# A change to a kernel

A Trainium2 kernel in Tile for eight cores. Each change is traced through the code before it is run; then its result is given, and at the end why.

## The reference

~~~python
import numpy as np
import jax
import jax.numpy as jnp
def _softmax(x, axis=-1):
    return jax.nn.softmax(x, axis=axis)
def _gelu(x):
    return jax.nn.gelu(x, approximate=True)
def _silu(x):
    return jax.nn.silu(x)
def _sigmoid(x):
    return jax.nn.sigmoid(x)
def _layernorm(x, axis=-1, eps=1e-05):
    m = jnp.mean(x, axis=axis, keepdims=True)
    v = jnp.var(x, axis=axis, keepdims=True)
    return (x - m) / jnp.sqrt(v + eps)
def _scatter_add(tgt, idx, src, axis=0):
    return tgt.at[idx].add(src)
def _segment_sum(src, seg, n):
    return jax.ops.segment_sum(src, seg, n)
kernel_name = 'mk_recurrent_d1_jaxref_r8_1aa4d4'
def setup_float32(seed: int=0):
    np.random.seed(seed)
    _w = jnp.asarray
    def _L0_attn_setup():
        import jax, jax.numpy as jnp
        import numpy as np
        DIM = 128
        DIM_HEADS = 128
        HEADS = 8
        DHEAD = DIM_HEADS // HEADS
        EPS = 1e-06
        def _l2norm(t, axis=-1):
            n = jnp.sqrt(jnp.sum(t * t, axis=axis, keepdims=True))
            return t / jnp.maximum(n, 1e-12)
        key = jax.random.key(0)
        k1, k2, k3 = jax.random.split(key, 3)
        x = jax.random.normal(k1, (8, 512, DIM), dtype=jnp.float32)
        norm_weight = jnp.ones((DIM,), dtype=jnp.float32)
        w_qkv = jax.random.normal(k2, (3 * DIM_HEADS, DIM), dtype=jnp.float32) * (1.0 / np.sqrt(DIM))
        temperature = jnp.zeros((HEADS, 1, 1), dtype=jnp.float32)
        w_out = jax.random.normal(k3, (DIM, DIM_HEADS), dtype=jnp.float32) * (1.0 / np.sqrt(DIM_HEADS))
        return {'x': x, 'norm_weight': norm_weight, 'w_qkv': w_qkv, 'temperature': temperature, 'w_out': w_out}
    _L0_attn_in = _L0_attn_setup()
    def _L0_ffn_setup():
        import jax, jax.numpy as jnp
        import numpy as np
        B, S, D, E, F = (2, 256, 128, 8, 512)
        key = jax.random.key(0)
        ks = jax.random.split(key, 4)
        return {'hidden_states': jax.random.normal(ks[0], (B, S, D), dtype=jnp.float32), 'Wr': jax.random.normal(ks[1], (D, E), dtype=jnp.float32) * (1.0 / np.sqrt(D)), 'W1': jax.random.normal(ks[2], (E, D, F), dtype=jnp.float32) * (1.0 / np.sqrt(D)), 'b1': jnp.zeros((E, F), dtype=jnp.float32), 'W2': jax.random.normal(ks[3], (E, F, D), dtype=jnp.float32) * (1.0 / np.sqrt(F)), 'b2': jnp.zeros((E, D), dtype=jnp.float32)}
    _L0_ffn_in = _L0_ffn_setup()
    _d = {'L0_attn_x': _L0_attn_in['x'], 'L0_attn_norm_weight': _L0_attn_in['norm_weight'], 'L0_attn_w_qkv': _L0_attn_in['w_qkv'], 'L0_attn_temperature': _L0_attn_in['temperature'], 'L0_attn_w_out': _L0_attn_in['w_out'], 'L0_ffn_Wr': _L0_ffn_in['Wr'], 'L0_ffn_W1': _L0_ffn_in['W1'], 'L0_ffn_b1': _L0_ffn_in['b1'], 'L0_ffn_W2': _L0_ffn_in['W2'], 'L0_ffn_b2': _L0_ffn_in['b2']}
    _x0 = _d['L0_attn_x']
    _d['L0_attn_x'] = jax.random.normal(jax.random.fold_in(jax.random.key(0), 1), (2, 1024, 128), dtype=_x0.dtype)
    del _x0
    return _d
def reference_float32(L0_attn_x, L0_attn_norm_weight, L0_attn_w_qkv, L0_attn_temperature, L0_attn_w_out, L0_ffn_Wr, L0_ffn_W1, L0_ffn_b1, L0_ffn_W2, L0_ffn_b2):
    def _L0_attn_ref(x, norm_weight, w_qkv, temperature, w_out):
        import jax, jax.numpy as jnp
        import numpy as np
        DIM = 128
        DIM_HEADS = 128
        HEADS = 8
        DHEAD = DIM_HEADS // HEADS
        EPS = 1e-06
        def _l2norm(t, axis=-1):
            n = jnp.sqrt(jnp.sum(t * t, axis=axis, keepdims=True))
            return t / jnp.maximum(n, 1e-12)
        b, n, _ = x.shape
        ms = jnp.mean(x * x, axis=-1, keepdims=True)
        xn = x * jax.lax.rsqrt(ms + EPS) * norm_weight
        qkv = jnp.einsum('bnc,oc->bno', xn, w_qkv)
        qkv = qkv.reshape(b, n, 3, HEADS, DHEAD).transpose(2, 0, 3, 4, 1)
        q, k, v = (qkv[0], qkv[1], qkv[2])
        q = _l2norm(q)
        k = _l2norm(k)
        q = q * jnp.exp(temperature)
        sim = jnp.einsum('bhin,bhjn->bhij', q, k)
        attn = jax.nn.softmax(sim, axis=-1)
        out = jnp.einsum('bhij,bhjn->bhin', attn, v)
        out = out.transpose(0, 3, 1, 2).reshape(b, n, HEADS * DHEAD)
        return jnp.einsum('bnc,oc->bno', out, w_out)
    def _L0_ffn_ref(hidden_states, Wr, W1, b1, W2, b2):
        import jax, jax.numpy as jnp
        import numpy as np
        B, S, D, E, F = (2, 256, 128, 8, 512)
        b, s, d = hidden_states.shape
        e = Wr.shape[1]
        x = hidden_states.reshape(b * s, d)
        router_logits = x @ Wr
        router_probs = jax.nn.softmax(router_logits, axis=-1)
        expert_idx = jnp.argmax(router_probs, axis=-1)
        p_max = jnp.max(router_probs, axis=-1, keepdims=True)
        def expert_mlp(w1, bb1, w2, bb2):
            h = jax.nn.gelu(x @ w1 + bb1, approximate=False)
            return h @ w2 + bb2
        outs = jax.vmap(expert_mlp)(W1, b1, W2, b2)
        onehot = jax.nn.one_hot(expert_idx, e, dtype=x.dtype)
        next_states = jnp.einsum('te,etd->td', onehot, outs)
        out = p_max * next_states
        return out.reshape(b, s, d)
    x = L0_attn_x
    xn = _layernorm(x, axis=-1)
    s = _L0_attn_ref(xn, L0_attn_norm_weight, L0_attn_w_qkv, L0_attn_temperature, L0_attn_w_out)
    g = _silu(_L0_ffn_ref(xn, L0_ffn_Wr, L0_ffn_W1, L0_ffn_b1, L0_ffn_W2, L0_ffn_b2))
    x = x + s * g
    return x
_drawn_inputs = setup_float32
def setup_float32(seed=0):
    import zlib
    import numpy as np
    out = dict(_drawn_inputs(seed))
    spreads = {'L0_attn_norm_weight': (1.0, 0.6),
     'L0_attn_temperature': (0.0, 2.0),
     'L0_ffn_b1': (0.0, 0.8),
     'L0_ffn_b2': (0.0, 0.8)}
    factors = {}
    for name, (base, spread) in spreads.items():
        noise = np.random.default_rng([zlib.crc32(name.encode()), seed]).standard_normal(out[name].shape)
        drawn = base * np.exp(spread * noise) if base else spread * noise
        out[name] = jnp.asarray(drawn.astype(out[name].dtype))
    for name, factor in factors.items():
        out[name] = (out[name] * factor).astype(out[name].dtype)
    return out
def setup_inputs():
    return {k: jnp.asarray(v).astype(jnp.bfloat16) for k, v in setup_float32(0).items()}
def reference(**inputs):
    out = reference_float32(**{k: v.astype(jnp.float32) for k, v in inputs.items()})
    return jax.tree.map(lambda v: v.astype(jnp.bfloat16), out)
~~~

## The kernel

This version passes the check below.

~~~python
from contextlib import ExitStack
from concourse import bass, mybir
from concourse.libnrt import get_dma_mask_from_physical, logical_to_physical_core_id, PhysicalAddress
F32 = mybir.dt.float32
F16 = mybir.dt.float16
BF = mybir.dt.bfloat16
I32 = mybir.dt.int32
ACT = mybir.ActivationFunctionType
ALU = mybir.AluOpType
AX = mybir.AxisListType
ENG = mybir.EngineType
NE, FF, D, C = 8, 512, 128, 64
NS = NE * C
def input_shard_spec():
    return {"L0_attn_x": ("core_a", ("core_b", "hbm"), None)}
def kernel(tc, ins, outs):
    nc = tc.nc
    x, out = ins["L0_attn_x"], outs[0]
    wr, w1, w2 = ins["L0_ffn_Wr"], ins["L0_ffn_W1"], ins["L0_ffn_W2"]
    b1, b2 = ins["L0_ffn_b1"], ins["L0_ffn_b2"]
    wqkv, wout = ins["L0_attn_w_qkv"], ins["L0_attn_w_out"]
    nw, temp = ins["L0_attn_norm_weight"], ins["L0_attn_temperature"]
    V, S, G, T = nc.vector, nc.scalar, nc.gpsimd, nc.tensor
    with (
        tc.sbuf_pool(name="wk", bufs=1) as wk,
        tc.psum_pool(name="ps", bufs=8) as psp,
        tc.manual_schedule(engines={ENG.PE, ENG.Activation, ENG.DVE, ENG.Pool, ENG.SP}),
    ):
        def mm(o, l, r, **k):
            k.setdefault("start", True)
            k.setdefault("stop", True)
            T.matmul(o, lhsT=l, rhs=r, **k)
        def psum(shape, dt, name):
            return psp.tile(shape, dt, name=name, tag="ps")
        def sb(shape, dt, name):
            return wk.tile(shape, dt, name=name)
        x_sb = sb([128, 2, D], BF, "x_sb")
        wr_sb = sb([128, NE], BF, "wr_sb")
        wq_sb = sb([128, 3, D], BF, "wq_sb")
        wo_sb = sb([64, 2, D], BF, "wo_sb")
        b1w = sb([16, FF], BF, "b1w")
        b2r = sb([NE, D], BF, "b2r")
        nw_sb = sb([128, 1], BF, "nw_sb")
        tp_sb = sb([128, 1], BF, "tp_sb")
        w1_sb = [sb([128, 2, FF], BF, f"w1_{k}") for k in range(4)]
        w2_sb = [sb([128, 2, 4, D], BF, f"w2_{k}") for k in range(4)]
        nc.sync.dma_start(out=x_sb[:], in_=x.rearrange("o (p j) d -> p (o j) d", j=2))
        nc.sync.dma_start(out=wr_sb[:], in_=wr[:, :])
        nc.sync.dma_start(out=wq_sb[:], in_=wqkv.rearrange("(p t) c -> p t c", t=3))
        b1v = b1[:, :]
        for k in range(4):
            nc.sync.dma_start(out=w1_sb[k][:], in_=w1[2 * k:2 * k + 2].rearrange("e d f -> d e f"))
            if k == 0:
                nc.sync.dma_start(out=b1w[:, 0:FF - 1], in_=bass.AP(tensor=b1v.tensor, offset=b1v.offset,
                                                                   ap=[[1, 2], [FF, NE], [1, FF - 1]]))
            if k == 1:
                tv = temp[:, :, 0]
                nc.sync.dma_start(out=tp_sb[:], in_=bass.AP(tensor=tv.tensor, offset=tv.offset, ap=[[1, 8], [0, 16], [1, 1]]))
        nc.sync.dma_start(out=wo_sb[:], in_=wout.rearrange("(p t) c -> p t c", t=2))
        nc.sync.dma_start(out=b2r[:], in_=b2[:, :])
        for k in range(2):
            nc.sync.dma_start(out=w2_sb[k][:], in_=w2[2 * k:2 * k + 2].rearrange("e (p c) d -> p e c d", c=4))
        NP = 34
        gall = sb([128, 8, NP], F32, "gall")
        every = sb([128, 8, 2 * D], BF, "every")
        ident = sb([128, 128], BF, "ident")
        ones = sb([128, 128], BF, "ones")
        nones = sb([128, 128], BF, "nones")
        cm = sb([128, 128], BF, "cm")
        tri = sb([128, 128], BF, "tri")
        eps = sb([128, 2], F32, "eps")
        ee = sb([128, 1], F32, "ee")
        ev = sb([128, 2], F32, "ev")
        ncap = sb([1, 1], F32, "ncap")
        G.dma_start(out=nw_sb[:], in_=nw.rearrange("(p o) -> p o", o=1))
        V.memset(ident[:], 1.0)
        V.memset(eps[:, 0:1], 1e-5)
        V.memset(eps[:, 1:2], 1e-11)
        V.memset(tri[:], -1.0)
        V.memset(cm[:], 1.0 / 128.0)
        V.memset(ones[:], 1.0)
        V.memset(nones[:], -1.0)
        V.memset(ee[:], 2.718281828459045)
        V.memset(ev[:], -0.5)
        V.memset(ncap[:], -float(C))
        V.memset(every[:, 1:8, :], 0.0)
        pid = V.partition_id()
        bsel = V.snap(pid - pid % 4).with_bounds(min_val=0, max_val=4)
        warm = sb([1, 2], F32, "warm")
        S.activation(warm[:, 0:1], eps[0:1, 0:1], ACT.Sqrt)
        G.affine_select(out=ident[:], in_=ident[:], compare_op=ALU.is_equal, fill=0.0, base=0,
                        pattern=[[-1, 128]], channel_multiplier=1)
        base = sb([1, 2, NE], BF, "base")
        G.iota(base[:], pattern=[[0, 2], [-256, NE]], base=2048, channel_multiplier=0, allow_small_or_imprecise_dtypes=True)
        G.affine_select(out=tri[:], in_=tri[:], compare_op=ALU.is_ge, fill=0.0, base=-1,
                        pattern=[[1, 128]], channel_multiplier=-1)
        ion = sb([128, NE, C], F16, "ion")
        G.iota(ion[:], pattern=[[-256, NE], [-1, C]], base=2048, channel_multiplier=0, allow_small_or_imprecise_dtypes=True)
        eb = sb([16, 2, 2, 4, C], BF, "eb")
        def fill_eb(fn, h):
            for q in range(2):
                i0 = 8 * q + 4 * h
                fn(eb[:, h, q], ident[0:16, i0:i0 + 4].rearrange("a (b o) -> a b o", o=1).broadcast_to([16, 4, C]))
        fill_eb(S.copy, 0)
        bl8 = sb([128, 8], BF, "bl8")
        G.memset(bl8[:], 1.0)
        G.affine_select(out=bl8[:], in_=bl8[:], compare_op=ALU.is_ge, fill=0.0, base=0,
                        pattern=[[-16, 8]], channel_multiplier=1)
        G.affine_select(out=bl8[:], in_=bl8[:], compare_op=ALU.is_ge, fill=0.0, base=15,
                        pattern=[[16, 8]], channel_multiplier=-1)
        first_exchange = ExitStack()
        cc = first_exchange.enter_context(tc.collective(replica_groups=[list(range(8))], shared_outs=[gall[:]], sems=1))
        nwf = sb([128, 1], F32, "nwf")
        G.tensor_copy(nwf[:], nw_sb[:])
        fill_eb(G.tensor_copy, 1)
        st = sb([128, 2, 6], F32, "st")
        mv = sb([128, 2, 2], F32, "mv")
        mean, var = mv[:, :, 0], mv[:, :, 1]
        pp = psum([128, 2, NE], F32, "p_p")
        pxT = psum([128, 256], BF, "p_xT")
        pw = psum([128, NE], F32, "p_w")
        for j in range(2):
            T.transpose(pxT[:, j * 128:(j + 1) * 128], x_sb[:, j, :], ident[:])
            V.bn_stats(st[:, j, :], x_sb[:, j, :])
        mm(pw[:], cm[:], wr_sb[:])
        mm(pp[:], ones[0:1, :], base[:], stop=False)
        xT = sb([128, 256], BF, "xT")
        S.copy(xT[:], pxT[:])
        wrc = sb([128, 2, NE], BF, "wrc")
        wrf = sb([128, NE], F32, "wrf")
        xc = sb([128, 2, D], BF, "xc")
        V.bn_aggr(mv[:, 0, :], st[:, 0, :])
        V.tensor_tensor(wrc[:, 0, :], wr_sb[:], pw[:], ALU.subtract)
        V.bn_aggr(mv[:, 1, :], st[:, 1, :])
        V.tensor_tensor(wrf[:], wr_sb[:], pw[:], ALU.subtract)
        V.tensor_scalar(xc[:, 0, :], x_sb[:, 0, :], mv[:, 0, 0:1], None, ALU.subtract)
        V.tensor_tensor(wrc[:, 1, :], wrf[:], wrc[:, 0, :], ALU.subtract)
        V.tensor_scalar(xc[:, 1, :], x_sb[:, 1, :], mv[:, 1, 0:1], None, ALU.subtract)
        pwT = psum([128, 3, D], BF, "p_wT")
        for t in range(3):
            T.transpose(pwT[:, t, :], wq_sb[:, t, :], ident[:])
        pl = psum([128, 2, NE], F32, "p_l")
        for j in range(2):
            for i in range(2):
                mm(pl[:, j, :], xT[:, j * 128:(j + 1) * 128], wrc[:, i, :], start=i == 0, stop=i == 1)
        pxc = psum([128, 256], BF, "p_xcT")
        for j in range(2):
            T.transpose(pxc[:, j * 128:(j + 1) * 128], xc[:, j, :], ident[:])
        sd = sb([128, 2, 2], F32, "sd")
        S.activation(sd[:, 0, :], var, ACT.Sqrt, bias=eps[:, 0:1])
        S.activation(sd[:, 1, :], var, ACT.Sqrt, bias=eps[:, 1:2], scale=1.0 + 1e-6)
        wT = sb([128, 3 * D], BF, "wT")
        wTv = wT[:].rearrange("c (p t) -> c t p", t=3)
        S.mul(wTv[:, :, 0:86], pwT[:, :, 0:86], nwf[:])
        xcT = sb([128, 256], BF, "xcT")
        S.copy(xcT[:], pxc[:])
        lc = sb([128, 2, NE], F32, "lc")
        S.copy(lc[:], pl[:])
        mx = sb([128, 2, 1], F32, "mx")
        V.reduce_max(mx[:, :, 0], pl[:], axis=AX.X)
        rs = sb([128, 2, 2], F32, "rs")
        V.reciprocal(rs[:], sd[:])
        mask = sb([128, 2, NE], BF, "mask")
        V.tensor_tensor(mask[:], pl[:], mx[:].broadcast_to([128, 2, NE]), ALU.is_equal)
        mm(pp[:], tri[:], mask[:], start=False, stop=False)
        mm(pp[:, 1, :], nones[:], mask[:, 0, :], start=False)
        pct = psum([1, NE], F32, "p_ct")
        for j in range(2):
            mm(pct[:], ones[:, 0:1], mask[:, j, :], start=j == 0, stop=j == 1)
        xn = sb([128, 2, D], BF, "xn")
        for j in range(2):
            V.tensor_scalar(xn[:, j, :], xc[:, j, :], rs[:, 0, j:j + 1], None, ALU.mult)
        over = sb([1, NE], F32, "over")
        flag = sb([1, 1], F32, "flag")
        S.activation(over[:], pct[:], ACT.Relu, bias=ncap[:], accum_out=flag[:])
        cd = sb([128, 2, NE], F32, "cd")
        code = sb([128, 2], F32, "code")
        for j in range(2):
            V.tensor_tensor_reduce(out=cd[:, j, :], in0=pp[:, j, :], in1=mask[:, j, :], scale=1.0, scalar=0.0,
                                   op0=ALU.mult, op1=ALU.max, accum_out=code[:, j:j + 1])
        def bank(ph, h, cp):
            mm(ph[:], b1w[:, 2 * cp:FF - 1:4], eb[:, h], stop=False)
        phs = {}
        pqk = [psum([128, 2 * D], F32, f"p_qk{j}") for j in range(2)]
        qk = sb([128, 2, 2, D], BF, "qk")
        for j in range(2):
            mm(pqk[j][:], xcT[:, j * 128:(j + 1) * 128], wT[:, 0:2 * D])
            S.mul(qk[:, j].rearrange("p t c -> p (t c)"), pqk[j][:], rs[:, 1, j:j + 1])
        phs[0, 0] = psum([128, 2, 256], F32, "ph00")
        bank(phs[0, 0], 0, 0)
        S.mul(wTv[:, :, 86:128], pwT[:, :, 86:128], nwf[:])
        S.activation(warm[:, 1:2], eps[0:1, 0:1], ACT.Gelu)
        oh = sb([128, 2, NS], BF, "oh")
        ionf = ion[:].rearrange("p e c -> p (e c)")
        def one_hot(h, j):
            s = slice(h * 256, h * 256 + 256)
            V.tensor_scalar(oh[:, j, s], ionf[:, s], code[:, j:j + 1], None, ALU.is_equal)
        sq = sb([128, 2, 2, D], BF, "sq")
        one_hot(0, 0)
        one_hot(0, 1)
        one_hot(1, 0)
        for j in range(2):
            V.tensor_mul(sq[:, j], qk[:, j], qk[:, j])
        one_hot(1, 1)
        own = sb([128, 2, 1], F32, "own")
        far = sb([128, 2, 16], F32, "far")
        onb = sb([128, 2, 16], F32, "onb")
        G.tensor_tensor(own[:, :, 0], bl8[:, 0:2], bl8[:, 2:4], ALU.add)
        G.tensor_tensor(own[:, :, 0], own[:, :, 0], bl8[:, 4:6], ALU.add)
        G.tensor_tensor(own[:, :, 0], own[:, :, 0], bl8[:, 6:8], ALU.add)
        G.tensor_scalar(far[:], own[:].broadcast_to([128, 2, 16]), 1e14, -1e14, ALU.mult, ALU.add)
        G.tensor_scalar(onb[:], own[:].broadcast_to([128, 2, 16]), -1e30, 1e30, ALU.mult, ALU.add)
        G.tensor_scalar(onb[:], onb[:], 1.0, None, ALU.max)
        ly = sb([128, 2, NE], F32, "ly")
        for j in range(2):
            G.tensor_scalar(ly[:, j, :], lc[:, j, :], mx[:, j, :], rs[:, 0, j:j + 1], ALU.subtract, ALU.mult)
        tpf = sb([128, 1], F32, "tpf")
        G.tensor_copy(tpf[:], tp_sb[:])
        et = sb([128, 1], F32, "et")
        G.tensor_tensor(et[:], ee[:], tpf[:], ALU.pow)
        def gather(ps, o_, h):
            for j in range(2):
                mm(ps[:], xn[:, j, :], o_[:, j, h * 256:(h + 1) * 256], start=j == 0, stop=j == 1)
        psel = [psum([128, 256], F32, f"p_sel{h}") for h in range(2)]
        gather(psel[0], oh, 0)
        pS = psum([128, 32], F32, "p_s")
        pN = psum([128, 2], F32, "p_n")
        for j in range(2):
            for g in range(4):
                s = slice(32 * g, 32 * g + 32)
                mm(pS[s, :], qk[:, j, 0, s], qk[:, j, 1, s], start=j == 0, stop=j == 1)
        for t in range(2):
            for j in range(2):
                mm(pN[:, t:t + 1], sq[:, j, t, :], ones[:, 0:1], start=j == 0, stop=j == 1)
        gather(psel[1], oh, 1)
        pay = sb([128, NP], F32, "pay")
        V.tensor_tensor(pay[:, 0:32], pS[:], far[:].rearrange("p b j -> p (b j)"), ALU.add)
        V.tensor_copy(pay[:, 32:34], pN[:])
        inc = cc.remote_dma_broadcast_einops(gall[:], pay[:], remote_sem=cc.sems[0], repeat="R p f -> S p R f")
        V.tensor_copy(w2_sb[2][0:1, 0, 0, 0:1], pay[0:1, 0:1])
        nc.sync.dma_start(out=w2_sb[2][:], in_=w2[4:6].rearrange("e (p c) d -> p e c d", c=4))
        for h in range(2):
            nc.sync.dma_start(out=w2_sb[3][:, h], in_=w2[6 + h].rearrange("(p c) d -> p c d", c=4))
        xs = sb([128, NS], BF, "xs")
        for h in range(2):
            V.tensor_copy(xs[:, h * 256:h * 256 + 256], psel[h][:])
        accd = sb([128, 2, D], BF, "accd")
        G.memset(accd[:], 0.0)
        cc.wait_inc(cc.sems[0], inc, acquire=[gall[:]])
        first_exchange.close()
        th = sb([128, 2, NE], F32, "th")
        S.activation(th[:], ly[:], ACT.Tanh, scale=0.5)
        ht = sb([128, 2, 4, 256], BF, "ht")
        def up(ph, ht_, xs_, h, cp):
            for q in range(2):
                c = 2 * cp + q
                for e in range(4 * h, 4 * h + 4):
                    s = slice((e - 4 * h) * C, (e - 4 * h) * C + C)
                    mm(ph[:, q, s], w1_sb[e // 2][:, e % 2, c::4], xs_[:, e * C:e * C + C], start=False,
                       stop=q == 1 and e % 4 == 3)
            S.activation(ht_[:, h, 2 * cp:2 * cp + 2, :], ph[:], ACT.Gelu)
        def transposed(po_, o_, q):
            for k in range(2):
                for j in range(2):
                    T.transpose(po_[:, k, j, :], o_[:, j, (2 * q + k) * 128:(2 * q + k + 1) * 128], ident[:])
        oht = sb([128, 4, 2, 128], BF, "oht")
        vT = sb([128, 256], BF, "vT")
        woT = sb([128, D], BF, "woT")
        poh = [psum([128, 2, 2, 128], BF, f"p_oh{q}") for q in range(2)]
        transposed(poh[0], oh, 0)
        V.tensor_copy(oht[:, 0:2], poh[0][:])
        up(phs[0, 0], ht, xs, 0, 0)
        phs[0, 1] = psum([128, 2, 256], F32, "ph01")
        bank(phs[0, 1], 0, 1)
        up(phs[0, 1], ht, xs, 0, 1)
        phs[1, 0] = psum([128, 2, 256], F32, "ph10")
        bank(phs[1, 0], 1, 0)
        up(phs[1, 0], ht, xs, 1, 0)
        phs[1, 1] = psum([128, 2, 256], F32, "ph11")
        bank(phs[1, 1], 1, 1)
        up(phs[1, 1], ht, xs, 1, 1)
        pv = psum([128, 256], F32, "p_v")
        mm(pv[:], wT[:, 2 * D:3 * D], xcT[:])
        pwo = psum([128, 2, 64], BF, "p_wo")
        for t in range(2):
            T.transpose(pwo[:, t, :], wo_sb[:, t, :], ident[0:64, 0:64])
        transposed(poh[1], oh, 1)
        dn = sb([128, 2, NE], F32, "dn")
        ex = sb([128, 2, NE], F32, "ex")
        pm = sb([128, 2], F32, "pm")
        cf = sb([128, 2], F32, "cf")
        V.tensor_scalar(dn[:], th[:], -1.0, 1.0, ALU.mult, ALU.add)
        V.reciprocal(dn[:], dn[:])
        V.scalar_tensor_tensor(ex[:], th[:], 1.0, dn[:], ALU.add, ALU.mult)
        V.reduce_sum(pm[:], ex[:], axis=AX.X)
        gs = sb([128, NP], F32, "gs")
        n2 = sb([128, 2], F32, "n2")
        rn = sb([128, 2], F32, "rn")
        V.reduce_sum(gs[:, 32:34], gall[:, bass.ds(bsel, 4), 32:34].rearrange("p r f -> p f r"), axis=AX.X)
        V.tensor_scalar(n2[:], gs[:, 32:34], 1e-24, None, ALU.max)
        G.tensor_tensor(rn[:], n2[:], ev[:], ALU.pow)
        V.reduce_sum(gs[:, 0:32], gall[:, bass.ds(bsel, 4), 0:32].rearrange("p r f -> p f r"), axis=AX.X)
        V.reciprocal(pm[:], pm[:])
        hp = sb([128, 2], F32, "hp")
        V.tensor_scalar(hp[:], pm[:], 0.5, None, ALU.mult)
        V.tensor_tensor(cf[:], hp[:], rs[:, 1, :], ALU.mult)
        V.tensor_copy(vT[:], pv[:])
        V.tensor_copy(woT[:].rearrange("c (p t) -> c t p", t=2), pwo[:])
        rk = sb([128, 32], F32, "rk")
        V.transpose(rk[:], rn[:, 1:2].broadcast_to([128, 32]))
        rq = sb([128, 1], F32, "rq")
        V.tensor_scalar(rq[:], rn[:, 0:1], et[:], 0.5, ALU.mult, ALU.mult)
        sim = sb([128, 32], F32, "sim")
        smx = sb([128, 2], F32, "smx")
        V.tensor_tensor_reduce(out=sim[:], in0=gs[:, 0:32], in1=rk[:], scale=rq[:], scalar=-3e38, op0=ALU.mult,
                               op1=ALU.max, accum_out=smx[:, 0:1])
        V.tensor_scalar(smx[:, 1:2], smx[:, 0:1], -1.0, None, ALU.mult)
        tt = sb([128, 32], F32, "tt")
        S.activation(tt[:], sim[:], ACT.Tanh, bias=smx[:, 1:2])
        V.tensor_copy(oht[:, 2:4], poh[1][:])
        dd = sb([128, 32], F32, "dd")
        V.scalar_tensor_tensor(dd[:], tt[:], -1.0, onb[:].rearrange("p b j -> p (b j)"), ALU.mult, ALU.add)
        V.reciprocal(dd[:], dd[:])
        ex2 = sb([128, 32], F32, "ex2")
        sm = sb([128, 1], F32, "sm")
        V.scalar_tensor_tensor(ex2[:], tt[:], 1.0, dd[:], ALU.add, ALU.mult, accum_out=sm[:])
        V.reciprocal(sm[:], sm[:])
        at = sb([128, 32], BF, "at")
        V.tensor_scalar(at[:], ex2[:], sm[:], None, ALU.mult)
        y = sb([128, 4, D], BF, "y")
        def down(po, ht_, k):
            mm(po[:], eb[0:8, k // 2, 0, (2 * k) % 4:(2 * k) % 4 + 2].rearrange("a b c -> a (b c)"), b2r[:], stop=False)
            for c in range(4):
                for h in range(2):
                    s = (2 * k + h) % 4 * C
                    mm(po[h * 64:h * 64 + 64, :], ht_[:, k // 2, c, s:s + C], w2_sb[k][:, h, c, :], start=False, stop=c == 3)
        po = []
        acc = []
        for k in range(4):
            po.append(psum([128, D], F32, f"po{k}"))
            down(po[k], ht, k)
            S.copy(y[:, k, :], po[k][:])
        acc = [psum([128, D], F32, f"acc{j}") for j in range(2)]
        for j in range(2):
            mm(acc[j][:], ident[:], accd[:, j, :], stop=False)
        for k in range(3):
            for j in range(2):
                mm(acc[j][:], oht[:, k, j, :], y[:, k, :], start=False, stop=False)
        p1 = psum([128, 128], F32, "p_t1")
        for g in range(4):
            s = slice(32 * g, 32 * g + 32)
            mm(p1[s, :], at[s, :], woT[s, :])
        t1 = sb([128, 128], BF, "t1")
        V.tensor_copy(t1[:], p1[:])
        for j in range(2):
            mm(acc[j][:], oht[:, 3, j, :], y[:, 3, :], start=False)
        p3 = [psum([128, D], F32, f"p_so{j}") for j in range(2)]
        for j in range(2):
            mm(p3[j][:], vT[:, j * 128:(j + 1) * 128], t1[:])
        tz = sb([128, 2, D], F32, "tz")
        g = sb([128, 2, D], F32, "g")
        o = sb([128, 2, D], BF, "o")
        for j in range(2):
            S.activation(tz[:, j, :], acc[j][:], ACT.Tanh, scale=hp[:, j:j + 1])
        for j in range(2):
            V.scalar_tensor_tensor(tz[:, j, :], tz[:, j, :], 1.0, acc[j][:], ALU.add, ALU.mult)
        for j in range(2):
            V.scalar_tensor_tensor(g[:, j, :], p3[j][:], cf[:, j:j + 1], tz[:, j, :], ALU.mult, ALU.mult)
        for j in range(2):
            V.tensor_add(o[:, j, :], g[:, j, :], x_sb[:, j, :])
        of = o[:].rearrange("p j d -> p (j d)")
        ov = out.rearrange("b t d -> (b t d)").rearrange("(r p f) -> p r f", r=8, p=128)
        nc.sync.dma_start(out=ov[:, 0, :], in_=of)
        with tc.collective(replica_groups=[list(range(8))], shared_outs=[every[:]], sems=2) as cc:
            for arm in tc.SwitchCoreId([ENG.Pool], n=128):
                lg = arm.logical
                first, r = lg - lg % 8, lg % 8
                def phys(q):
                    return logical_to_physical_core_id(first + q, arm.node_id_4, trn_type="TRN2")
                if r:
                    pa = PhysicalAddress.from_phys(phys(0), node_id=arm.node_id_4)
                    cc.remote_dma(every[:, r, :], of, remote_sem=cc.sems[r // 4], pid=pa.pnc, routing_id=pa.rid,
                                  dma_engine_mask=get_dma_mask_from_physical(phys(r), phys(0)))
                else:
                    cc.wait_entry_barrier(synchronizes=[every[:]])
                    for half in range(2):
                        n = sum(bin(get_dma_mask_from_physical(phys(q), phys(0))).count("1")
                                for q in range(max(1, half * 4), half * 4 + 4))
                        cc.wait_inc(cc.sems[half], n, acquire=[every[:, half * 4:half * 4 + 4, :]])
        nc.sync.dma_start(out=ov[:, 1:4, :], in_=every[:, 1:4, :])
        nc.sync.dma_start(out=ov[:, 4:8, :], in_=every[:, 4:8, :])
~~~

## The check

Each version is built for the chip and then run in the instruction-level simulator with its race detector on. The run must end, and the outputs must be finite and agree with the reference within bounds. A version can fail by a data race, a semaphore race, a deadlock, NaN or inf, wrong values, a read of memory that it has not written, or a refusal by the build. The simulator fills memory that was never written with NaN and refuses most reads of bytes that still belong to an earlier tile. Tile gives a tile its slot at its first write; tiles of one tag take their slots in the order in which the code first writes them, while other ready work may be reordered; a deadlock over slots is found when the kernel is built.

## Change 1, to the kernel above

~~~diff
--- before.py
+++ after.py
@@ -38,8 +38,8 @@
         wr_sb = sb([128, NE], BF, "wr_sb")
         wq_sb = sb([128, 3, D], BF, "wq_sb")
         wo_sb = sb([64, 2, D], BF, "wo_sb")
-        b1w = sb([16, FF], BF, "b1w")
-        b2r = sb([NE, D], BF, "b2r")
+        b1w = sb([128, FF], BF, "b1w")
+        b2r = sb([128, D], BF, "b2r")
         nw_sb = sb([128, 1], BF, "nw_sb")
         tp_sb = sb([128, 1], BF, "tp_sb")
         w1_sb = [sb([128, 2, FF], BF, f"w1_{k}") for k in range(4)]
@@ -47,17 +47,15 @@
         nc.sync.dma_start(out=x_sb[:], in_=x.rearrange("o (p j) d -> p (o j) d", j=2))
         nc.sync.dma_start(out=wr_sb[:], in_=wr[:, :])
         nc.sync.dma_start(out=wq_sb[:], in_=wqkv.rearrange("(p t) c -> p t c", t=3))
-        b1v = b1[:, :]
         for k in range(4):
             nc.sync.dma_start(out=w1_sb[k][:], in_=w1[2 * k:2 * k + 2].rearrange("e d f -> d e f"))
-            if k == 0:
-                nc.sync.dma_start(out=b1w[:, 0:FF - 1], in_=bass.AP(tensor=b1v.tensor, offset=b1v.offset,
-                                                                   ap=[[1, 2], [FF, NE], [1, FF - 1]]))
+            if k < 2:
+                nc.sync.dma_start(out=b1w[32 * k:32 * k + 8, :], in_=b1[:, :])
             if k == 1:
                 tv = temp[:, :, 0]
                 nc.sync.dma_start(out=tp_sb[:], in_=bass.AP(tensor=tv.tensor, offset=tv.offset, ap=[[1, 8], [0, 16], [1, 1]]))
         nc.sync.dma_start(out=wo_sb[:], in_=wout.rearrange("(p t) c -> p t c", t=2))
-        nc.sync.dma_start(out=b2r[:], in_=b2[:, :])
+        nc.sync.dma_start(out=b2r[0:NE, :], in_=b2[:, :])
         for k in range(2):
             nc.sync.dma_start(out=w2_sb[k][:], in_=w2[2 * k:2 * k + 2].rearrange("e (p c) d -> p e c d", c=4))
         NP = 34
@@ -96,23 +94,32 @@
                         pattern=[[1, 128]], channel_multiplier=-1)
         ion = sb([128, NE, C], F16, "ion")
         G.iota(ion[:], pattern=[[-256, NE], [-1, C]], base=2048, channel_multiplier=0, allow_small_or_imprecise_dtypes=True)
-        eb = sb([16, 2, 2, 4, C], BF, "eb")
-        def fill_eb(fn, h):
-            for q in range(2):
-                i0 = 8 * q + 4 * h
-                fn(eb[:, h, q], ident[0:16, i0:i0 + 4].rearrange("a (b o) -> a b o", o=1).broadcast_to([16, 4, C]))
-        fill_eb(S.copy, 0)
+        eb8 = sb([128, 8, 1], F32, "eb8")
+        eb = sb([128, 8, C], BF, "eb")
+        V.reduce_sum(eb8[:, :, 0], ident[:].rearrange("p (g r) -> p r g", g=4)[:, 0:8, :], axis=AX.X)
+        S.copy(eb[:], eb8[:].broadcast_to([128, 8, C]))
+        G.memset(b2r[:], 0.0)
+        nwf = sb([128, 1], F32, "nwf")
+        G.tensor_copy(nwf[:], nw_sb[:])
+        for c in range(2, 4):
+            G.dma_start(out=b1w[32 * c:32 * c + 8, :], in_=b1[:, :])
         bl8 = sb([128, 8], BF, "bl8")
         G.memset(bl8[:], 1.0)
         G.affine_select(out=bl8[:], in_=bl8[:], compare_op=ALU.is_ge, fill=0.0, base=0,
                         pattern=[[-16, 8]], channel_multiplier=1)
         G.affine_select(out=bl8[:], in_=bl8[:], compare_op=ALU.is_ge, fill=0.0, base=15,
                         pattern=[[16, 8]], channel_multiplier=-1)
+        own = sb([128, 2, 1], F32, "own")
+        far = sb([128, 2, 16], F32, "far")
+        onb = sb([128, 2, 16], F32, "onb")
+        G.tensor_tensor(own[:, :, 0], bl8[:, 0:2], bl8[:, 2:4], ALU.add)
+        G.tensor_tensor(own[:, :, 0], own[:, :, 0], bl8[:, 4:6], ALU.add)
+        G.tensor_tensor(own[:, :, 0], own[:, :, 0], bl8[:, 6:8], ALU.add)
+        G.tensor_scalar(far[:], own[:].broadcast_to([128, 2, 16]), 1e14, -1e14, ALU.mult, ALU.add)
+        G.tensor_scalar(onb[:], own[:].broadcast_to([128, 2, 16]), -1e30, 1e30, ALU.mult, ALU.add)
+        G.tensor_scalar(onb[:], onb[:], 1.0, None, ALU.max)
         first_exchange = ExitStack()
         cc = first_exchange.enter_context(tc.collective(replica_groups=[list(range(8))], shared_outs=[gall[:]], sems=1))
-        nwf = sb([128, 1], F32, "nwf")
-        G.tensor_copy(nwf[:], nw_sb[:])
-        fill_eb(G.tensor_copy, 1)
         st = sb([128, 2, 6], F32, "st")
         mv = sb([128, 2, 2], F32, "mv")
         mean, var = mv[:, :, 0], mv[:, :, 1]
@@ -154,14 +161,15 @@
         S.mul(wTv[:, :, 0:86], pwT[:, :, 0:86], nwf[:])
         xcT = sb([128, 256], BF, "xcT")
         S.copy(xcT[:], pxc[:])
-        lc = sb([128, 2, NE], F32, "lc")
-        S.copy(lc[:], pl[:])
         mx = sb([128, 2, 1], F32, "mx")
         V.reduce_max(mx[:, :, 0], pl[:], axis=AX.X)
         rs = sb([128, 2, 2], F32, "rs")
         V.reciprocal(rs[:], sd[:])
         mask = sb([128, 2, NE], BF, "mask")
         V.tensor_tensor(mask[:], pl[:], mx[:].broadcast_to([128, 2, NE]), ALU.is_equal)
+        lc = sb([128, 2, NE], F32, "lc")
+        S.copy(lc[:], pl[:])
+        S.mul(wTv[:, :, 86:128], pwT[:, :, 86:128], nwf[:])
         mm(pp[:], tri[:], mask[:], start=False, stop=False)
         mm(pp[:, 1, :], nones[:], mask[:, 0, :], start=False)
         pct = psum([1, NE], F32, "p_ct")
@@ -178,17 +186,24 @@
         for j in range(2):
             V.tensor_tensor_reduce(out=cd[:, j, :], in0=pp[:, j, :], in1=mask[:, j, :], scale=1.0, scalar=0.0,
                                    op0=ALU.mult, op1=ALU.max, accum_out=code[:, j:j + 1])
-        def bank(ph, h, cp):
-            mm(ph[:], b1w[:, 2 * cp:FF - 1:4], eb[:, h], stop=False)
         phs = {}
         pqk = [psum([128, 2 * D], F32, f"p_qk{j}") for j in range(2)]
         qk = sb([128, 2, 2, D], BF, "qk")
         for j in range(2):
             mm(pqk[j][:], xcT[:, j * 128:(j + 1) * 128], wT[:, 0:2 * D])
             S.mul(qk[:, j].rearrange("p t c -> p (t c)"), pqk[j][:], rs[:, 1, j:j + 1])
-        phs[0, 0] = psum([128, 2, 256], F32, "ph00")
-        bank(phs[0, 0], 0, 0)
-        S.mul(wTv[:, :, 86:128], pwT[:, :, 86:128], nwf[:])
+        def banks(phs):
+            for q in range(2):
+                for g in range(4):
+                    h, cp = g // 2, g % 2
+                    r = slice(32 * g, 32 * g + 8)
+                    mm(phs[h, cp][:, q, :], b1w[r, 2 * cp + q::4], eb[r, 4 * h:4 * h + 4, :], start=q == 0, stop=False)
+        pv = psum([128, 256], F32, "p_v")
+        mm(pv[:], wT[:, 2 * D:3 * D], xcT[:])
+        for h in range(2):
+            for cp in range(2):
+                phs[h, cp] = psum([128, 2, 256], F32, f"ph{h}{cp}")
+        banks(phs)
         S.activation(warm[:, 1:2], eps[0:1, 0:1], ACT.Gelu)
         oh = sb([128, 2, NS], BF, "oh")
         ionf = ion[:].rearrange("p e c -> p (e c)")
@@ -196,21 +211,14 @@
             s = slice(h * 256, h * 256 + 256)
             V.tensor_scalar(oh[:, j, s], ionf[:, s], code[:, j:j + 1], None, ALU.is_equal)
         sq = sb([128, 2, 2, D], BF, "sq")
+        vT = sb([128, 256], BF, "vT")
         one_hot(0, 0)
         one_hot(0, 1)
+        V.tensor_mul(sq[:, 0], qk[:, 0], qk[:, 0])
         one_hot(1, 0)
-        for j in range(2):
-            V.tensor_mul(sq[:, j], qk[:, j], qk[:, j])
+        V.tensor_mul(sq[:, 1], qk[:, 1], qk[:, 1])
         one_hot(1, 1)
-        own = sb([128, 2, 1], F32, "own")
-        far = sb([128, 2, 16], F32, "far")
-        onb = sb([128, 2, 16], F32, "onb")
-        G.tensor_tensor(own[:, :, 0], bl8[:, 0:2], bl8[:, 2:4], ALU.add)
-        G.tensor_tensor(own[:, :, 0], own[:, :, 0], bl8[:, 4:6], ALU.add)
-        G.tensor_tensor(own[:, :, 0], own[:, :, 0], bl8[:, 6:8], ALU.add)
-        G.tensor_scalar(far[:], own[:].broadcast_to([128, 2, 16]), 1e14, -1e14, ALU.mult, ALU.add)
-        G.tensor_scalar(onb[:], own[:].broadcast_to([128, 2, 16]), -1e30, 1e30, ALU.mult, ALU.add)
-        G.tensor_scalar(onb[:], onb[:], 1.0, None, ALU.max)
+        V.tensor_copy(vT[:], pv[:])
         ly = sb([128, 2, NE], F32, "ly")
         for j in range(2):
             G.tensor_scalar(ly[:, j, :], lc[:, j, :], mx[:, j, :], rs[:, 0, j:j + 1], ALU.subtract, ALU.mult)
@@ -264,26 +272,17 @@
                 for j in range(2):
                     T.transpose(po_[:, k, j, :], o_[:, j, (2 * q + k) * 128:(2 * q + k + 1) * 128], ident[:])
         oht = sb([128, 4, 2, 128], BF, "oht")
-        vT = sb([128, 256], BF, "vT")
         woT = sb([128, D], BF, "woT")
         poh = [psum([128, 2, 2, 128], BF, f"p_oh{q}") for q in range(2)]
         transposed(poh[0], oh, 0)
         V.tensor_copy(oht[:, 0:2], poh[0][:])
-        up(phs[0, 0], ht, xs, 0, 0)
-        phs[0, 1] = psum([128, 2, 256], F32, "ph01")
-        bank(phs[0, 1], 0, 1)
-        up(phs[0, 1], ht, xs, 0, 1)
-        phs[1, 0] = psum([128, 2, 256], F32, "ph10")
-        bank(phs[1, 0], 1, 0)
-        up(phs[1, 0], ht, xs, 1, 0)
-        phs[1, 1] = psum([128, 2, 256], F32, "ph11")
-        bank(phs[1, 1], 1, 1)
-        up(phs[1, 1], ht, xs, 1, 1)
-        pv = psum([128, 256], F32, "p_v")
-        mm(pv[:], wT[:, 2 * D:3 * D], xcT[:])
         pwo = psum([128, 2, 64], BF, "p_wo")
         for t in range(2):
             T.transpose(pwo[:, t, :], wo_sb[:, t, :], ident[0:64, 0:64])
+        V.tensor_copy(woT[:].rearrange("c (p t) -> c t p", t=2), pwo[:])
+        for h in range(2):
+            for cp in range(2):
+                up(phs[h, cp], ht, xs, h, cp)
         transposed(poh[1], oh, 1)
         dn = sb([128, 2, NE], F32, "dn")
         ex = sb([128, 2, NE], F32, "ex")
@@ -304,8 +303,6 @@
         hp = sb([128, 2], F32, "hp")
         V.tensor_scalar(hp[:], pm[:], 0.5, None, ALU.mult)
         V.tensor_tensor(cf[:], hp[:], rs[:, 1, :], ALU.mult)
-        V.tensor_copy(vT[:], pv[:])
-        V.tensor_copy(woT[:].rearrange("c (p t) -> c t p", t=2), pwo[:])
         rk = sb([128, 32], F32, "rk")
         V.transpose(rk[:], rn[:, 1:2].broadcast_to([128, 32]))
         rq = sb([128, 1], F32, "rq")
@@ -329,11 +326,13 @@
         V.tensor_scalar(at[:], ex2[:], sm[:], None, ALU.mult)
         y = sb([128, 4, D], BF, "y")
         def down(po, ht_, k):
-            mm(po[:], eb[0:8, k // 2, 0, (2 * k) % 4:(2 * k) % 4 + 2].rearrange("a b c -> a (b c)"), b2r[:], stop=False)
-            for c in range(4):
+            for c in range(-1, 4):
                 for h in range(2):
                     s = (2 * k + h) % 4 * C
-                    mm(po[h * 64:h * 64 + 64, :], ht_[:, k // 2, c, s:s + C], w2_sb[k][:, h, c, :], start=False, stop=c == 3)
+                    if c < 0:
+                        mm(po[h * 64:h * 64 + 64, :], eb[:, 2 * k + h, :], b2r[:], stop=False)
+                    else:
+                        mm(po[h * 64:h * 64 + 64, :], ht_[:, k // 2, c, s:s + C], w2_sb[k][:, h, c, :], start=False, stop=c == 3)
         po = []
         acc = []
         for k in range(4):
@@ -358,14 +357,16 @@
         for j in range(2):
             mm(p3[j][:], vT[:, j * 128:(j + 1) * 128], t1[:])
         tz = sb([128, 2, D], F32, "tz")
-        g = sb([128, 2, D], F32, "g")
+        az = sb([128, 2, D], F32, "az")
+        g = sb([128, 2, D], BF, "g")
         o = sb([128, 2, D], BF, "o")
         for j in range(2):
             S.activation(tz[:, j, :], acc[j][:], ACT.Tanh, scale=hp[:, j:j + 1])
-        for j in range(2):
-            V.scalar_tensor_tensor(tz[:, j, :], tz[:, j, :], 1.0, acc[j][:], ALU.add, ALU.mult)
-        for j in range(2):
-            V.scalar_tensor_tensor(g[:, j, :], p3[j][:], cf[:, j:j + 1], tz[:, j, :], ALU.mult, ALU.mult)
+            S.mul(az[:, j, :], acc[j][:], cf[:, j:j + 1])
+        for j in range(2):
+            V.scalar_tensor_tensor(tz[:, j, :], tz[:, j, :], 1.0, az[:, j, :], ALU.add, ALU.mult)
+        for j in range(2):
+            V.tensor_tensor(g[:, j, :], p3[j][:], tz[:, j, :], ALU.mult)
         for j in range(2):
             V.tensor_add(o[:, j, :], g[:, j, :], x_sb[:, j, :])
         of = o[:].rearrange("p j d -> p (j d)")
~~~

### Trace

1. The diff, in order.
 - `b1w` and `b2r` grow to 128 partitions. Bytes per partition are unchanged (1024 and 256).
 - b1 is loaded by sync DMAs into rows 0:8 and 32:40, and b2 into `b2r[0:NE, :]`.
 - `eb8` and a new `eb` [128, 8, C] replace the old `eb`. `G.memset(b2r[:], 0.0)` is added, `nwf` moves up, and two Pool DMAs load b1 rows 64:72 and 96:104.
 - `own`, `far`, `onb` move before the first collective.
 - `lc` moves after `mask`, and the second `wTv` multiply moves before `pqk`.
 - `banks` replaces `bank`. `pv` and four `ph` tiles are now written early, and `vT` is copied early.
 - `sq` is split between the `one_hot` calls.
 - The `up` calls run in one loop, with `pwo` and `woT` before them.
 - `down` takes its bias from `eb` and `b2r` with K=128.
 - The tail adds `az` and makes `g` bf16.

2. `eb8` and `eb`. The view `"p (g r) -> p r g"` with g=4 gives r of 32, cut to 0:8. The sum over g of `ident[p, 32g+r]` is 1 when p%32 == r, otherwise 0. Partition 0 gives expert 0, partition 39 gives expert 7, partition 64 gives expert 0, and partition 8 gives all zeros. The output is F32. The broadcast [128,8,1] to [128,8,64] matches `eb`. The DVE reads `ident` after Pool's affine_select, a dependency that Tile tracks. Sound.

3. `banks`. Are rows and columns right? For g=0, r is 0:8 and the target is `phs[0,0]`. For g=1, r is 32:40 and cp=1. For g=2, r is 64:72 and h=1. For g=3, r is 96:104 and the target is `phs[1,1]`. `b1w[r, 2*cp+q::4]` has 128 columns with f = 4p+c, as in `w1_sb[...][:, e % 2, c::4]`. The moving operand `eb[r, 4h:4h+4, :]` has 256 columns. The four b1 loads write every row that is read, at full width 512, so column 511 is present for c=3.

4. Bits in those banks. A `ph` tile is 2*256*4 = 2048 bytes, one bank. At q=0, `start=True` clears the bank's bits in all quadrants and writes columns 0:256. At q=1, `start=False` finds clear bits and overwrites. `up` then accumulates on both halves. Could two row tiles meet in one bank? Each g owns its own bank, so the four row tiles write four different banks, and q=1 returns to a bank with the same row tile. The full-array `up` matmuls come after a dependency on `xs`, which needs `psel` read by the DVE, and the `psel` matmuls follow the banks on PE, whose matmuls complete in order. No row-tile collision.

5. PSUM slots, with 8 drawn from a free pool. First writes run pxT, pw, pp, pwT, pl, pxc, pct, pqk0, which is eight. pqk1 takes a freed one (pxT after the `xT` copy). pv and ph00 to ph11 need five more. pw is freed by `wrc`/`wrf`, pp by `code`, pwT by the moved `S.mul`, pl by `lc`, `mx` and `mask`, and pxc and pct by ACT. None of those readers needs a later PE instruction. Next are psel0, pS, pN, psel1. With the four ph tiles this makes eight live once pv and pqk are gone. pv is freed by `V.tensor_copy(vT[:], pv[:])`, which stands on the DVE before `pay` and needs only earlier PE work. Then poh0 takes the slot of pS or pN after `pay`, and pwo takes the other: four ph + psel0 + psel1 + poh0 + pwo = 8 at most. The `up` loop frees one ph per Gelu, and poh1 and the po tiles follow. A strict rotation would put poh0 on ph00's slot, but the pool takes free slots. No cycle follows from the printed lines.

6. The `wTv` order. pqk reads `wT[:, 0:256]` and pv reads 256:384. With o = 3p+t, columns 256:384 need p from 85 on, and both multiplies now precede pv. `nwf` is written before either. Closed.

7. `own`, `far`, `onb` read only `bl8`, which is complete above them. `lc` is written before `ly` reads it. `vT` and `woT` are written before p3 and p1.

8. `down`. For k=0, h=0: `eb[:, 0, :]` is [128, 64] and `b2r[:]` is [128, 128], into `po[0:64]`. For h=1 the output is 64:128, other quadrants, so its start does not clear the first half. The last, k=3, h=1, uses expert 7. `eb[:, 7, :]` is 1 at partitions 7, 39, 71 and 103, so rows 39, 71 and 103 of `b2r` must be zero and row 7 must hold b2[7].

9. Who writes `b2r`? Two instructions: `nc.sync.dma_start(out=b2r[0:NE, :], in_=b2[:, :])`, among the loads at the top, and `G.memset(b2r[:], 0.0)`, after `eb`. Is the memset ahead of the DMA? In the code's order it is behind. It covers all 128 partitions, rows 0:8 included. Tile records a write-after-write dependency from program order, so the memset waits for the DMA and then zeroes what it loaded. This is no race but a fixed order. No later line writes `b2r`; the remaining Pool DMAs go to `b1w`. Every row is therefore zero when `down` reads it.

10. The effect. The bias product is exactly 0 for every expert, so `po` holds only h @ W2. The reference draws b2 with spread 0.8, so every token's FFN value loses a term of about 0.8 per element before p_max and silu. The gate changes by a few tenths and multiplies s, on all cores. The result is finite and far above bf16 rounding.

11. The tail. `az` = acc*cf on ACT, `tz` = (tanh+1)*az, `g` = p3*tz. This is the same product as before in another order. `tensor_tensor` has one PSUM input. bf16 `g` adds only rounding.

12. Weighing. Step 9 holds on every schedule: the zeroing of `b2r` is ordered after its load. No earlier refusal, race or cycle was found; slot pressure in step 5 is the only other risk. The expected end is a completed run with finite outputs that lack b2.

Verdict before the run: it gives wrong values (chance of passing: 4 in 100).

### Result

The version gave wrong values.

~~~text
AssertionError: relative error 6.947126e-02 > 2e-2
assert 0.06947126250453597 < 0.02
~~~

## Trying a fix

Step 9 found this fault: `G.memset(b2r[:], 0.0)` follows the load of `b2r[0:NE, :]` and wipes it. The message's relative error of about 0.0695 against the bound 2e-2 fits the missing b2. The zeroing must come first, over the whole tile, because `down` reads all 128 rows.

~~~diff
--- before.py
+++ after.py
@@ -56,4 +56,5 @@
                 nc.sync.dma_start(out=tp_sb[:], in_=bass.AP(tensor=tv.tensor, offset=tv.offset, ap=[[1, 8], [0, 16], [1, 1]]))
         nc.sync.dma_start(out=wo_sb[:], in_=wout.rearrange("(p t) c -> p t c", t=2))
+        G.memset(b2r[:], 0.0)
         nc.sync.dma_start(out=b2r[0:NE, :], in_=b2[:, :])
         for k in range(2):
@@ -99,5 +100,4 @@
         V.reduce_sum(eb8[:, :, 0], ident[:].rearrange("p (g r) -> p r g", g=4)[:, 0:8, :], axis=AX.X)
         S.copy(eb[:], eb8[:].broadcast_to([128, 8, C]))
-        G.memset(b2r[:], 0.0)
         nwf = sb([128, 1], F32, "nwf")
         G.tensor_copy(nwf[:], nw_sb[:])
~~~

With the memset first, the load waits for it and leaves b2 in rows 0:8 and zeros in rows 8:128. The ones of `eb` at partitions 39, 71 and 103 then meet zeros. The memset needs nothing earlier, so the wait on the sync queue closes no cycle, and no space total changes. The remaining risk is a second numeric slip hidden by the missing bias; the `banks` indices and the tail product agree with the old code. Chance of passing: 93 in 100.

The patched version passed the check.

The pass confirms the cause: with the zeroing ahead of the load, and nothing else altered, the error falls within the bound, so no second numeric slip above it was hidden. The patch cures the fault and keeps the whole change. It gives up only the sync queue's freedom from Pool: the load of `b2r`, and the `w2_sb` loads behind it, now follow a memset. The patched version was not run on a chip.

## Why change 1 failed

Tile orders two writes of the same bytes as the code writes them, so the last full write decides what a later read finds. That comes from its write-after-write tracking, and no race can show it. Before the change `b2r` was `sb([NE, D], BF, "b2r")`, the load was its only writer, and `down` read `eb[0:8, ...]` against just those rows, so no fill was needed. A chip would give the failing version's wrong values too, since the order is enforced; not run.

The trace in hindsight. The verdict was right. Step 9 decided it, by placing the memset behind the load and finding no later writer of `b2r`; step 8 supplied what `b2r` must hold. Both hold.

The recounts agree: ones at partitions 7, 39, 71 and 103 for expert 7; 2*256*4 = 2048 bytes for a `ph` tile; four ph, two psel, `poh0` and `pwo` make 8; `poh0` is the nineteenth first write and `ph00` the eleventh.

Step 10's "a few tenths" was an estimate, not computed. Step 5's choice of free slots over rotation rested on the pool's behaviour. The first run settled that no slot cycle stops the build, since it reached the value comparison. The patched version's pass then bears out steps 2, 3, 4, 6, 7 and 11 on values, within the bound.

To carry over. When an operand is widened to full partitions and the zero fill also covers the live rows, check that the fill stands before the load of those rows in program order: Tile keeps the written order, so a late fill erases the data without any race. A fill that touches none of the live rows may stand on either side of the load.
